# Reordered start-up (input load, first LayerNorm, first query/key split) and a retimed schedule for interleaved projections, ring uses and softmax-sum matmuls

A Trainium2 kernel in raw Bass, reviewed for correctness before it was run.

## The reference

~~~python
import numpy as np
import jax
import jax.numpy as jnp
def _softmax(x, axis=-1):
    return jax.nn.softmax(x, axis=axis)
def _gelu(x):
    return jax.nn.gelu(x, approximate=True)
def _silu(x):
    return jax.nn.silu(x)
def _sigmoid(x):
    return jax.nn.sigmoid(x)
def _layernorm(x, axis=-1, eps=1e-05):
    m = jnp.mean(x, axis=axis, keepdims=True)
    v = jnp.var(x, axis=axis, keepdims=True)
    return (x - m) / jnp.sqrt(v + eps)
def _scatter_add(tgt, idx, src, axis=0):
    return tgt.at[idx].add(src)
def _segment_sum(src, seg, n):
    return jax.ops.segment_sum(src, seg, n)
kernel_name = 'mk_adaln_d1_jaxref_r4_8c4e5a'
def setup_inputs(seed: int=0):
    np.random.seed(seed)
    _w = jnp.asarray
    def _L0_attn_setup():
        import jax, jax.numpy as jnp
        import numpy as np
        B, S, D, H, WIN = (2, 512, 256, 16, 128)
        DK = D // H
        NEG_INF = float('-inf')
        def _sliding_window_softmax(scores):
            b, h, s, _ = scores.shape
            nb = s // WIN
            causal = jnp.tril(jnp.ones((s, s), dtype=bool)).reshape(1, 1, nb, WIN, nb, WIN)
            sc = scores.reshape(b, h, nb, WIN, nb, WIN)
            sc = jnp.where(causal, sc, NEG_INF)
            m = jnp.max(sc, axis=-1, keepdims=True)
            e = jnp.exp(sc - jnp.where(jnp.isfinite(m), m, 0.0))
            e = jnp.where(causal, e, 0.0)
            denom = jnp.sum(e, axis=-1, keepdims=True)
            probs = e / jnp.where(denom == 0.0, 1.0, denom)
            return probs.reshape(b, h, s, s)
        key = jax.random.key(seed)
        ks = jax.random.split(key, 9)
        sc = 1.0 / np.sqrt(D)
        def w(k):
            return jax.random.normal(k, (D, D), jnp.float32) * sc
        def b(k):
            return jax.random.normal(k, (D,), jnp.float32) * 0.01
        return {'x': jax.random.normal(ks[0], (B, S, D), jnp.float32), 'Wq_w': w(ks[1]), 'Wq_b': b(jax.random.fold_in(ks[1], 1)), 'Wk_w': w(ks[2]), 'Wk_b': b(jax.random.fold_in(ks[2], 1)), 'Wv_w': w(ks[3]), 'Wv_b': b(jax.random.fold_in(ks[3], 1)), 'Wo_w': w(ks[4]), 'Wo_b': b(jax.random.fold_in(ks[4], 1))}
    _L0_attn_in = _L0_attn_setup()
    def _L0_ffn_setup():
        import jax, jax.numpy as jnp
        import numpy as np
        import math
        BETA = 0.9
        THRESHOLD = 1.0
        NUM_STEPS = 5
        ALPHA = 2.0
        @jax.custom_vjp
        def spike_fn(u):
            return (u > 0).astype(u.dtype)
        def _spike_fwd(u):
            return (spike_fn(u), u)
        def _spike_bwd(u, g):
            s = jnp.pi / 2.0 * ALPHA * u
            return (g * (ALPHA / 2.0) / (1.0 + s * s),)
        spike_fn.defvjp(_spike_fwd, _spike_bwd)
        key = jax.random.key(seed)
        k1, k2, k3 = jax.random.split(key, 3)
        n_embd = 256
        x = jax.random.normal(k1, (4, 512, n_embd), dtype=jnp.float32)
        W_fc = jax.random.normal(k2, (4 * n_embd, n_embd), dtype=jnp.float32) / math.sqrt(n_embd)
        W_proj = jax.random.normal(k3, (n_embd, 4 * n_embd), dtype=jnp.float32) / math.sqrt(4 * n_embd)
        return {'x': x, 'W_fc': W_fc, 'W_proj': W_proj}
    _L0_ffn_in = _L0_ffn_setup()
    _L0_c = _w((lambda *s: np.random.randn(*s).astype(np.float32) * 0.05)(8, 256))
    _L0_wmod = _w((lambda *s: np.random.randn(*s).astype(np.float32) * 0.05)(256, 6 * 256) * 256 ** (-0.5))
    _d = {'L0_attn_x': _L0_attn_in['x'], 'L0_attn_Wq_w': _L0_attn_in['Wq_w'], 'L0_attn_Wq_b': _L0_attn_in['Wq_b'], 'L0_attn_Wk_w': _L0_attn_in['Wk_w'], 'L0_attn_Wk_b': _L0_attn_in['Wk_b'], 'L0_attn_Wv_w': _L0_attn_in['Wv_w'], 'L0_attn_Wv_b': _L0_attn_in['Wv_b'], 'L0_attn_Wo_w': _L0_attn_in['Wo_w'], 'L0_attn_Wo_b': _L0_attn_in['Wo_b'], 'L0_ffn_W_fc': _L0_ffn_in['W_fc'], 'L0_ffn_W_proj': _L0_ffn_in['W_proj'], 'L0_c': _L0_c, 'L0_wmod': _L0_wmod}
    _x0 = _d['L0_attn_x']
    _d['L0_attn_x'] = jax.random.normal(jax.random.fold_in(jax.random.key(seed), 1), (8, 1024, 256), dtype=_x0.dtype)
    del _x0
    return _d
def reference(L0_attn_x, L0_attn_Wq_w, L0_attn_Wq_b, L0_attn_Wk_w, L0_attn_Wk_b, L0_attn_Wv_w, L0_attn_Wv_b, L0_attn_Wo_w, L0_attn_Wo_b, L0_ffn_W_fc, L0_ffn_W_proj, L0_c, L0_wmod):
    def _L0_attn_ref(x, Wq_w, Wq_b, Wk_w, Wk_b, Wv_w, Wv_b, Wo_w, Wo_b):
        import jax, jax.numpy as jnp
        import numpy as np
        B, S, D, H, WIN = (2, 512, 256, 16, 128)
        DK = D // H
        NEG_INF = float('-inf')
        def _sliding_window_softmax(scores):
            b, h, s, _ = scores.shape
            nb = s // WIN
            causal = jnp.tril(jnp.ones((s, s), dtype=bool)).reshape(1, 1, nb, WIN, nb, WIN)
            sc = scores.reshape(b, h, nb, WIN, nb, WIN)
            sc = jnp.where(causal, sc, NEG_INF)
            m = jnp.max(sc, axis=-1, keepdims=True)
            e = jnp.exp(sc - jnp.where(jnp.isfinite(m), m, 0.0))
            e = jnp.where(causal, e, 0.0)
            denom = jnp.sum(e, axis=-1, keepdims=True)
            probs = e / jnp.where(denom == 0.0, 1.0, denom)
            return probs.reshape(b, h, s, s)
        b, s, d = x.shape
        q = (x @ Wq_w.T + Wq_b).reshape(b, s, H, DK).transpose(0, 2, 1, 3)
        k = (x @ Wk_w.T + Wk_b).reshape(b, s, H, DK).transpose(0, 2, 1, 3)
        v = (x @ Wv_w.T + Wv_b).reshape(b, s, H, DK).transpose(0, 2, 1, 3)
        attn_scores = jnp.einsum('bhqd,bhkd->bhqk', q, k) / np.sqrt(DK)
        if WIN < s:
            attn_scores = _sliding_window_softmax(attn_scores)
        attn_probs = jax.nn.softmax(attn_scores, axis=-1)
        attn_out = jnp.einsum('bhqk,bhkd->bhqd', attn_probs, v)
        attn_out = attn_out.transpose(0, 2, 1, 3).reshape(b, s, d)
        return attn_out @ Wo_w.T + Wo_b
    def _L0_ffn_ref(x, W_fc, W_proj):
        import jax, jax.numpy as jnp
        import numpy as np
        import math
        BETA = 0.9
        THRESHOLD = 1.0
        NUM_STEPS = 5
        ALPHA = 2.0
        @jax.custom_vjp
        def spike_fn(u):
            return (u > 0).astype(u.dtype)
        def _spike_fwd(u):
            return (spike_fn(u), u)
        def _spike_bwd(u, g):
            s = jnp.pi / 2.0 * ALPHA * u
            return (g * (ALPHA / 2.0) / (1.0 + s * s),)
        spike_fn.defvjp(_spike_fwd, _spike_bwd)
        h = jnp.square(jax.nn.relu(jnp.einsum('bsd,fd->bsf', x, W_fc)))
        y = jnp.einsum('bsf,df->bsd', h, W_proj)
        def step(mem, _):
            reset = jax.lax.stop_gradient(spike_fn(mem - THRESHOLD))
            mem_new = BETA * mem + y - reset * THRESHOLD
            spk = spike_fn(mem_new - THRESHOLD)
            return (mem_new, spk)
        mem0 = jnp.zeros_like(y)
        _, spks = jax.lax.scan(step, mem0, None, length=NUM_STEPS)
        return jnp.sum(spks, axis=0) / NUM_STEPS
    x = L0_attn_x
    mod = (_silu(L0_c) @ L0_wmod).reshape(L0_c.shape[0], 6, 1, -1)
    sa, ca, ga, sb, cb, gb = (mod[:, 0], mod[:, 1], mod[:, 2], mod[:, 3], mod[:, 4], mod[:, 5])
    ga = (2 * (ga >= 0) - 1) * jnp.maximum(jnp.abs(ga), 0.25)
    gb = (2 * (gb >= 0) - 1) * jnp.maximum(jnp.abs(gb), 0.25)
    h = _layernorm(x, axis=-1) * (1 + ca) + sa
    x = x + ga * _L0_attn_ref(h, L0_attn_Wq_w, L0_attn_Wq_b, L0_attn_Wk_w, L0_attn_Wk_b, L0_attn_Wv_w, L0_attn_Wv_b, L0_attn_Wo_w, L0_attn_Wo_b)
    h = _layernorm(x, axis=-1) * (1 + cb) + sb
    x = x + gb * _L0_ffn_ref(h, L0_ffn_W_fc, L0_ffn_W_proj)
    return x
_drawn_inputs = setup_inputs
def setup_inputs(seed=0):
    import zlib
    import numpy as np
    out = dict(_drawn_inputs(seed))
    spreads = {}
    factors = {'L0_attn_Wq_w': 8.0,
     'L0_attn_Wq_b': 64.0,
     'L0_attn_Wk_w': 8.0,
     'L0_attn_Wk_b': 64.0,
     'L0_attn_Wv_w': 6.143,
     'L0_attn_Wv_b': 8.0,
     'L0_attn_Wo_w': 6.157,
     'L0_attn_Wo_b': 23.235}
    for name, (base, spread) in spreads.items():
        noise = np.random.default_rng([zlib.crc32(name.encode()), seed]).standard_normal(out[name].shape)
        drawn = base * np.exp(spread * noise) if base else spread * noise
        out[name] = jnp.asarray(drawn.astype(out[name].dtype))
    for name, factor in factors.items():
        out[name] = (out[name] * factor).astype(out[name].dtype)
    return out
~~~

## The kernel before

This version passed the check below.

Parts that the change does not touch are left out, as marked.

~~~python
from contextlib import ExitStack
import concourse.bass as bass
from concourse import mybir
F32 = mybir.dt.float32
BF16 = mybir.dt.bfloat16
ACT = mybir.ActivationFunctionType
ALU = mybir.AluOpType
AX_X = mybir.AxisListType.X
B, S, D, H, DK = 8, 1024, 256, 16, 16
FF = 4 * D
P = 128
NB = S // P
NT = D // P
NF = FF // P
QH = 4
NQ = H // QH
BANK = 512
EPS = 1e-5
MASKED = -1e30
QP = [0, 0, 0, 1, 1, 2]
KP = [0, 1, 2, 0, 1, 0]
KROWS = DK * len(QP)
VW = 32
ST_PARTS = 3
SPANS = [(0, 512), (512, 768), (768, 1024)]
UNITS = [
# ... lines 27 to 36 left out
NU = len(UNITS)
SUMMED = {(2, 0): 0, (5, 0): 1, (NU - 1, 1): 2}
NEEDS = {0: 0, 2: 1, 5: 2}
TILES = [[(7, 0)], [(6, 0), (0, 896)], [(5, 0), (1, 768)], [(4, 0), (2, 640)], [(3, 0)]]
NTILE = len(TILES)
SLOTS = 8 * NTILE
SLOT_OF = {i: 8 * t + off // P for t, tile in enumerate(TILES) for i, off in tile}
RING_HEAD = NTILE + 1
RING_S = QH * RING_HEAD
RING_MAX = QH * NTILE
RING_R = NU * QH // 2
# ... lines 48 to 57 left out
            out.append(("s", hh, t))
            if t == 1 and hh:
                out.append(("m", hh - 1, 0))
    return out + [("m", QH - 1, 0)]
RING = ring_order()
USE_HT1, USE_QK0, USE_V, USE_QK1, USE_SUM, USE_SUF = 0, 4, 8, 12, 16, 17
USES1 = 18
USE_AT, USE_O, USE_HT2, USE_F1, USE_F2 = 0, 4, 8, (12, 22), (20, 30)
USES2 = 32
SPREAD = [(10, 35), (-1, 35), (-1, 35), (-1, 35)]
EARLY_AT = {4: 1, 5: 1, 6: 2, 7: 1, NF: 3}
EARLY = sum(EARLY_AT.values())
BETWEEN = [{1: USE_HT1, 3: USE_HT1 + 1, 5: USE_HT1 + 2, 7: USE_HT1 + 3},
           {1: USE_QK0, 3: USE_QK0 + 1, 6: USE_QK0 + 2, 8: USE_QK0 + 3}]
SUMS_AT = {(2, 1): [(0, 0)], (2, 3): [(0, 1), (1, 0)], (3, 1): [(1, 1), (2, 0)], (3, 3): [(2, 1)]}
for _u in range(4, NU):
    SUMS_AT[_u, 1] = [(_u - 1, 0)]
    SUMS_AT[(_u, 3) if _u != 6 else (7, 0)] = [(_u - 1, 1)]
SUM_STEPS = {(4, 0): [("log", 0)], (4, 2): [("exp", 0)], (5, 1): [("hi", 0)], (6, 1): [("mid", 0)], (6, 2): [("copy", 1)],
             (7, 0): [("log", 1)], (7, 1): [("exp", 1)], (8, 0): [("hi", 1)], (8, 2): [("mid", 1)]}
INVERT = {4: 0, 7: 1}
PER = {
    "xin_loaded": 16, "mod1_loaded": 16, "xres_loaded": 16, "mod2_loaded": 32, "ffn_loaded": 48,
    "ln1_stats": 1, "ln1_aggr": 1, "ln1_log": 1, "ln1_exp": 1, "ln1_newton": 4, "xn1_ready": NB,
    "ln2_stats": 1, "ln2_aggr": 1, "ln2_log": 1, "ln2_exp": 1, "ln2_newton": 4, "xn2_ready": NB,
    "d1_ready": USES1, "d1_evac": USES1, "d2_ready": USES2, "d2_evac": USES2, "split0": 6, "split1": 6,
    "stored0": 32, "stored1": 32, "stack0": 384, "stack1": 384, "ring_ready": NQ * (RING_S + RING_R),
    "ring_free": NQ * (RING_MAX + RING_R), "turned": H, "max_hi": H, "max_lo": H, "st_ready": NQ * NU * QH,
    "e1_done": NQ * NU * QH, "d_ready": 3 * NQ, "d_copied": NQ, "r_log": 3 * NQ, "r_exp": 3 * NQ, "r_newton": 6 * NQ,
    "r_hi": 3 * NQ, "r_rest": 3 * NQ, "r_mid": 3 * NQ, "rp_ready": 3 * NQ, "e2_done": NQ * RING_R,
    "pv_ready": NQ, "pv_evac": 2 * NQ, "ot_ready": NQ, "o_rec": NQ, "o_norm": NQ, "v_ready": 1,
    "xres_ready": 3, "ao": 4, "x2_ready": 4, "sq_done": 16, "lif": 52, "fin": 8, "out_stored": 64,
}
C_ID, C_MQ, C_MT, C_SEL, C_DS, C_U, C_SA, C_OH, C_AB = 0, 128, 256, 384, 416, 672, 736, 864, 1888
C_END = 1890
# ... lines 93 to 114 left out
def build(nc, x, wqT, wkT, wvT, woT, bq, bk, bv, bo, wfcT, wprojT, cT, wmod, consts, out):
    mod_dram = nc.dram_tensor("mod_scratch", (B, 6 * D), F32).ap()
    part_dram = [nc.dram_tensor(f"{n}_parts", (3, D, S), BF16).ap() for n in "qk"]
    with ExitStack() as ctx:
        def sb(name, shape, dt=F32):
            return ctx.enter_context(nc.sbuf_tensor(name, shape, dt))
        def sem(name):
            return ctx.enter_context(nc.semaphore(name))
# ... lines 123 to 183 left out
        ring = [ctx.enter_context(nc.psum_tensor(f"ring{i}", [P, 2 * BANK], F32)) for i in range(2)]
        st = ctx.enter_context(nc.psum_tensor("st", [P, 2 * BANK], F32))
        dd = ctx.enter_context(nc.psum_tensor("dd", [P, 2 * BANK], F32))
# ... lines 187 to 205 left out
        def s_target(g, n):
            start, end = SPREAD[g]
            done = 0 if g else EARLY
            return min(RING_S - 1, done + max(0, (RING_S - 1 - done) * (n + 1 - start) // (end - start)))
# ... lines 210 to 221 left out
            with eng.Fori(0, B - 1) as b:
                row(b, False)
            row(B - 1, True)
        block = ctx.enter_context(nc.Block())
        @block.sync
        def _(sp):
            sp.dma_start(c_sb, consts).then_inc(consts_in, 16)
            sp.dma_start(c_T, cT).then_inc(consts_in, 16)
            sp.dma_start(wmod_sb, wmod.rearrange("(k p) n -> p k n", p=P)).then_inc(consts_in, 16)
            for t, w in ((w_q, wqT), (w_k, wkT), (w_v, wvT), (w_o, woT)):
                sp.dma_start(t[:, :, :], w.rearrange("(k p) n -> p k n", p=P)).then_inc(weights_in, 16)
            for n, v in enumerate((bq, bk)):
                sp.dma_start(b_qk[:, n, :], v).then_inc(weights_in, 16)
            for t, v in ((b_v, bv), (b_o, bo)):
                sp.dma_start(t[:, :], v.rearrange("(a n) -> a n", a=1).to_broadcast([P, D])).then_inc(weights_in, 16)
            sp.wait_ge(mod_step, 9)
            sp.dma_start(mod_dram, mod_sb).then_inc(s["out_stored"], 16)
            sp.wait_ge(s["out_stored"], 16)
            sp.wait_ge(ready, 1)
            x_rows = x.rearrange("b (t p) d -> p b t d", p=P)
            o_rows = out.rearrange("b (t p) d -> p b t d", p=P)
            mod_cols = mod_dram.rearrange("b (m n p) -> p b m n", p=P, n=3 * NT)
            mod_rows = mod_dram.rearrange("b (a c n) -> b a c n", a=2, c=3)
            def load_x(r):
                sp.dma_start(x_in[:, :, :].rearrange("p (b t) d -> p b t d", b=1), x_rows[:, bass.ds(r, 1), :, :]).then_inc(s["xin_loaded"], 16)
            def load_mod1(r):
                sp.dma_start(modc1[:, :].rearrange("p (b n) -> p b n", b=1), mod_cols[:, bass.ds(r, 1), 0, :],
                             allow_slow_non_contiguous=True).then_inc(s["mod1_loaded"], 16)
            def store_parts(r, ot):
                for t in range(2):
                    sp.wait_ge(s[f"split{ot}"], val(r, f"split{ot}", 3 * t + 3))
                    sp.dma_start(part_dram[t][:, P * ot:P * ot + P, :].rearrange("a p n -> p a n"),
                                 qk_p[:, t, :, :]).then_inc(s[f"stored{ot}"], 16)
            def load_stacks(r, g):
                f0 = QH * DK * g
                for stack, parts, dram in ((q_st, QP, part_dram[0]), (k_st, KP, part_dram[1])):
                    for n, a in enumerate(parts):
                        sp.dma_start(stack[DK * n:DK * n + DK, g % 2, :, :],
                                     dram[a, f0:f0 + QH * DK, :].rearrange("(h d) n -> d h n", h=QH),
                                     ).then_inc(s[f"stack{g % 2}"], 16)
            load_x(0)
            load_mod1(0)
            store_parts(0, 0)
            load_x(1)
            sp.wait_ge(s["stored0"], 32)
            load_stacks(0, 0)
            load_stacks(0, 1)
            store_parts(0, 1)
            def row(b, last):
                def scored(g):
                    sp.wait_ge(s["st_ready"], val(b, "st_ready", NU * QH * (g + 1)))
                if not last:
                    b_next = sp.snap(b + 1)
                    b_after = sp.snap((b + 2) % B)
                sp.dma_start(x_res[:, :, :].rearrange("p (b t) d -> p b t d", b=1), x_rows[:, bass.ds(b, 1), :, :]).then_inc(s["xres_loaded"], 16)
                sp.dma_start(modc2[:, :].rearrange("p (b n) -> p b n", b=1), mod_cols[:, bass.ds(b, 1), 1, :],
                             allow_slow_non_contiguous=True).then_inc(s["mod2_loaded"], 16)
                sp.dma_start(gates[:, :, :], mod_rows[bass.ds(b, 1), :, 2, :].to_broadcast([P, 2, D])).then_inc(s["mod2_loaded"], 16)
                if not last:
                    load_mod1(b_next)
# ... lines 282 to 287 left out
                if not last:
                    store_parts(b + 1, 0)
                    load_x(b_after)
                    stored = sp.snap(val(b + 1, "stored0", 32))
                    scored(2)
# ... lines 293 to 302 left out
                for c in range(4):
                    sp.wait_ge(s["fin"], val(b, "fin", 2 * c + 2))
                    sp.dma_start(o_rows[:, bass.ds(b, 1), 2 * c:2 * c + 2, :],
                                 acc[:, c, :].rearrange("p (b t d) -> p b t d", b=1, t=2),
                                 ).then_inc(s["out_stored"], 16)
            rows(sp, row)
            sp.wait_ge(s["out_stored"], 16 + B * PER["out_stored"])
        @block.tensor
        def _(pe):
            pe.wait_ge(consts_in, 48)
            pe.wait_ge(mod_step, 3)
            for n in range(3):
                for k in range(NT):
# ... lines 316 to 318 left out
            pe.wait_ge(weights_in, 128)
            pe.wait_ge(ready, 2)
            def take1(r, use):
                back = 1 if use < USE_V else 4
                if use >= back and not USE_V <= use < USE_V + 4:
                    pe.wait_ge(s["d1_evac"], val(r, "d1_evac", use - back + 1))
                return bank1(use)
            def take2(b, use):
# ... lines 327 to 329 left out
            def turn(take, r, use0, n, done, src, normed):
# ... lines 331 to 336 left out
                mm.then_inc(s[done], 1)
            def project_qk(r, ot, n):
                t, half = n // 2, n % 2
                ps = take1(r, (USE_QK0, USE_QK1)[ot] + n)
# ... lines 341 to 359 left out
            def behind_turned(r):
                pe.wait_ge(s["d1_evac"], val(r, "d1_evac", USE_SUM + 1))
                ps = bank1(USE_SUF)
                for g in range(NQ):
# ... lines 364 to 406 left out
            behind_turned(0)
            pe.wait_ge(s["d1_evac"], USES1)
            for n in range(RING_S):
                ring_use(0, 0, n, n, True)
# ... lines 411 to 414 left out
            def row(b, last):
                def sums(g, u, part):
                    pe.wait_ge(s["e1_done"], val(b, "e1_done", QH * (NU * g + u + 1)))
                    pieces = columns(u)
                    if len(pieces) == 1:
                        (j, qa, qb), _ = pieces[0]
                        mid = (qb - qa) // 2
                        pieces = [((j, qa, qa + mid), 0), ((j, qa + mid, qb), mid)]
                    if (u, part) == (5, 1):
                        pe.wait_ge(s["d_copied"], val(b, "d_copied", g + 1))
                    for strip, c in pieces[1:] if part else pieces[:1]:
                        for hh in range(QH):
                            mm = pe.matmul(dd[32 * hh:32 * hh + 32, strip[1]:strip[2]], d_ones[:, strip[0], :], strip_e(u, hh, c, strip),
                                           start=False, stop=False, skip_group_check=True)
                    if (u, part) in SUMMED:
                        mm.then_inc(s["d_ready"], 1)
                def one_over_sums(g, r1, u):
                    for pair in range(2):
                        r = r1 + 2 * u + pair
                        wait_ring(pe, b, *freed(r - 2, last))
                        if u in NEEDS and pair == 0:
                            pe.wait_ge(s["rp_ready"], val(b, "rp_ready", len(SPANS) * g + NEEDS[u] + 1))
                        for i in range(2):
                            hh = 2 * pair + i
                            for (j, qa, qb), c in columns(u):
                                mm = pe.matmul(ring[r % 2][:, BANK * i + c:BANK * i + c + qb - qa], sel[:, NB * hh + j:NB * hh + j + 1].to_broadcast([P, P]), r_p[:, qa:qb],
                                               start=True, stop=True, skip_group_check=True)
                        mm.then_inc(s["ring_ready"], 1)
                def outputs(g):
                    if g < len(BETWEEN) and not last:
                        pe.wait_ge(s["d1_evac"], val(b + 1, "d1_evac", 4 * g + 4))
                    for i in range(NB):
                        if i % 4 == 0:
# ... lines 448 to 450 left out
                for g in range(NQ):
                    r0, r1 = ring_base(g, last)
                    used = 0 if g else EARLY
                    for u in range(NU):
                        for hh in range(QH):
                            if r1 > r0:
                                while used < s_target(g, QH * u + hh):
                                    ring_use(b, g + 1, used, r0 + used)
                                    used += 1
                            n = QH * (NU * g + u) + hh
                            slot = st[:, BANK * (n % 2):BANK * (n % 2) + BANK]
                            if n % (NU * QH) < 2:
                                if g:
                                    pe.wait_ge(s["pv_evac"], val(b, "pv_evac", 2 * g - 1 + n % 2))
# ... lines 465 to 478 left out
                            if u == 2 and hh == 1:
                                if g:
                                    pe.wait_ge(s["o_norm"], val(b, "o_norm", g))
                                for half in range(2):
                                    pe.matmul(dd[:, BANK * half:BANK * half + BANK], seed_a[:, :], seed_b[:, BANK * half:BANK * half + BANK],
                                              start=True, stop=False, skip_group_check=True)
                            for uu, part in SUMS_AT.get((u, hh), ()):
                                sums(g, uu, part)
                    if r1 > r0:
                        ring_use(b, g + 1, RING_S - 1, r1 - 1)
                    one_over_sums(g, r1, 0)
                    for part in range(2):
                        sums(g, NU - 1, part)
                    def products(u):
                        pe.wait_ge(s["e2_done"], val(b, "e2_done", RING_R * g + 2 * (u + 1)))
                        if u == 0:
                            pe.matmul(st[:, BANK:2 * BANK], id_b[:, :], mask_t[:, P - 1:P].to_broadcast([P, BANK]),
                                      start=True, stop=False, skip_group_check=True)
                        for strip, c in columns(u):
                            for hh in range(QH):
                                mm = pe.matmul(st[32 * hh:32 * hh + 32, strip[1]:strip[2]], v1[:, strip[0], QH * g + hh, :],
                                               strip_e(u, hh, c, strip), start=(u == 0), stop=False, skip_group_check=True)
                        if u == NU - 1:
                            mm.then_inc(s["pv_ready"], 1)
                    for u in range(NU + 2):
                        if 0 < u < NU:
                            one_over_sums(g, r1, u)
                        if u == 1:
                            pe.wait_ge(s["e1_done"], val(b, "e1_done", QH * NU * (g + 1)))
                        if g < len(BETWEEN) and not last and u in BETWEEN[g]:
                            use = BETWEEN[g][u]
                            if use < USE_QK0:
                                turn(take1, b + 1, USE_HT1, use - USE_HT1, "d1_ready", x_in, "xn1_ready")
                            else:
                                project_qk(b + 1, 0, use - USE_QK0)
                        if u == 1:
                            products(0)
# ... lines 516 to 540 left out
                for half in range(2):
                    for f in range(NF):
# ... lines 543 to 549 left out
                        if half and not last and f in EARLY_AT:
                            if early == 0:
                                pe.wait_ge(s["d1_evac"], val(b + 1, "d1_evac", USES1))
                            for _ in range(EARLY_AT[f]):
                                ring_use(b + 1, 1, early, early)
# ... lines 555 to 571 left out
                            behind_turned(b + 1)
                if not last:
                    pe.wait_ge(s["d2_evac"], val(b, "d2_evac", USES2))
            rows(pe, row)
        @block.scalar
        def _(act):
            act.preload_act_table_set("natural_log_exp_and_others")
            act.wait_ge(consts_in, 48)
            act.activation(c_e, c_T, ACT.Exp, scale=-1.0).then_inc(mod_step, 1)
            act.wait_ge(ready, 1)
            def rstd_guess(r, ln):
                act.wait_ge(s[ln + "_aggr"], val(r, ln + "_aggr", 1))
                act.activation(ln_a[:, :], mv[:, :, 1], ACT.Ln, bias=eps[:, 0:1]).then_inc(s[ln + "_log"], 1)
                act.wait_ge(s[ln + "_log"], val(r, ln + "_log", 1))
                act.activation(rstd[:, :], ln_a[:, :], ACT.Exp, scale=-0.5).then_inc(s[ln + "_exp"], 1)
            def evac1(r, use):
                act.wait_ge(s["d1_ready"], val(r, "d1_ready", use + 1))
                return bank1(use)
            def evac2(b, use):
                act.wait_ge(s["d2_ready"], val(b, "d2_ready", use + 1))
                return bank2(use)
            def modulate(evac, r, use0, n, hT, modc, done):
                half, ft = n // NT, n % NT
                ps = evac(r, use0 + n)
                act.activation(hT[:, ft, BANK * half:BANK * half + BANK], ps, ACT.Identity,
                               bias=modc[:, ft:ft + 1], scale=modc[:, NT + ft:NT + ft + 1]).then_inc(s[done], 1)
            def evac_qk(r, ot, n):
                t, half = n // 2, n % 2
                cols = slice(BANK * half, BANK * half + BANK)
                if half == 0:
                    if t:
                        act.wait_ge(s[f"split{ot}"], val(r, f"split{ot}", 3))
                    elif ot:
                        act.wait_ge(s["split0"], val(r, "split0", 6))
                    if ot and not t:
                        act.wait_ge(s["stored0"], val(r, "stored0", 32))
                    elif not ot and not t and not isinstance(r, int):
                        act.wait_ge(s["stored1"], val(r, "stored1", 0))
                ps = evac1(r, (USE_QK0, USE_QK1)[ot] + n)
                act.activation(qk_f[:, cols], ps, ACT.Identity, bias=b_qk[:, t, ot:ot + 1])
                act.activation(qk_p[:, t, 0, cols], ps, ACT.Identity, bias=b_qk[:, t, ot:ot + 1]).then_inc(s["d1_evac"], 1)
            def evac_v(r, n):
                ps = evac1(r, USE_V + n)
                act.copy(v1[:, 2 * n:2 * n + 2, :, 0:DK],
                         ps.rearrange("p (i h d) -> p i h d", i=2, d=DK)).then_inc(s["d1_evac"], 1)
            def evac_behind(r):
                ps = evac1(r, USE_SUM)
                act.copy(suf_t[0:NB, :, 0:DK + 1],
                         ps[0:NB, 0:H * (DK + 1)].rearrange("i (h c) -> i h c", h=H)).then_inc(s["d1_evac"], 1)
            def evac_suf(r):
                ps = evac1(r, USE_SUF)
                act.copy(suf[:, :, :], ps.rearrange("p (g i) -> p g i", g=NQ)[:, :, 0:NB]).then_inc(s["d1_evac"], 1)
            def turned(g, n):
                hh = RING[n][1]
                act.copy(q_st[KROWS:KROWS + 16, g % 2, hh, :],
                         ring[n % 2][:, 0:BANK].bitcast(BF16)[KROWS:KROWS + 16, :]).then_inc(s["turned"], 1)
            def turned_early(r, n):
                if RING[n][0] == "m":
                    wait_ring(act, r, "ring_ready", n + 1)
                    turned(1, n)
            rstd_guess(0, "ln1")
            act.wait_ge(s["mod1_loaded"], 16)
            for n in range(4):
                modulate(evac1, 0, USE_HT1, n, hT1, modc1, "d1_evac")
            for n in range(4):
                evac_qk(0, 0, n)
            for n in range(4):
                evac_v(0, n)
            for n in range(4):
                evac_qk(0, 1, n)
            evac_behind(0)
            evac_suf(0)
            rstd_guess(1, "ln1")
            for n, use in enumerate(RING):
                if use[0] == "m":
                    act.wait_ge(s["ring_ready"], n + 1)
                    turned(0, n)
            for n in range(EARLY):
                turned_early(0, n)
            def row(b, last):
                def sum_copy(g, span):
                    cols = slice(*SPANS[span])
                    act.wait_ge(s["d_ready"], val(b, "d_ready", len(SPANS) * g + span + 1))
                    act.copy(r_b[:, cols], dd[:, cols]).then_inc(s["d_copied"], 1)
                def sum_log(g, span):
                    cols = slice(*SPANS[span])
                    if span == 1:
                        act.wait_ge(s["d_copied"], val(b, "d_copied", g + 1))
                    else:
# ... lines 661 to 674 left out
                for g in range(NQ):
                    r0, r1 = ring_base(g, last)
                    used = 0 if g else EARLY
                    for u in range(NU):
                        if g == 0 and u == 7:
                            act.wait_ge(s["out_stored"], val(b, "out_stored", 16))
                        for hh in range(QH):
                            n = QH * (NU * g + u) + hh
# ... lines 683 to 692 left out
                    if r1 > r0:
                        wait_ring(act, b, "ring_ready", r1)
                        turned(g + 1, RING_S - 1)
                    def second(u, pair):
                        wait_ring(act, b, *freed(r1 + 2 * u + pair, last))
                        v = e[:, 2 * pair:2 * pair + 2, BANK * u:BANK * u + BANK]
                        act.activation(v, v, ACT.Exp).then_inc(s["e2_done"], 1)
# ... lines 700 to 763 left out
        def _(dve):
            dve.wait_ge(mod_step, 1)
            dve.tensor_scalar(c_e, c_e, 1.0, None, ALU.add).then_inc(mod_step, 1)
            dve.wait_ge(mod_step, 2)
            dve.reciprocal(c_s, c_e).then_inc(mod_own, 1)
            dve.wait_ge(mod_own, 1)
            dve.tensor_tensor(c_s, c_s, c_T, ALU.mult).then_inc(mod_step, 1)
            dve.wait_ge(consts_in, 48)
            dve.tensor_copy(id_f[:, :], c_sb[:, C_ID:C_ID + P])
# ... lines 773 to 797 left out
            dve.tensor_scalar(gt, g_v[:, :, 2, :], 0.0, 2.0, ALU.is_ge, ALU.mult).then_inc(mod_own, 1)
            dve.scalar_tensor_tensor(out=ga, in0=g_v[:, :, 2, :], scalar=-1.0, in1=g_v[:, :, 2, :],
                                     op0=ALU.mult, op1=ALU.max).then_inc(mod_own, 1)
            dve.tensor_scalar(g_v[:, :, 1, :], g_v[:, :, 1, :], 1.0, None, ALU.add).then_inc(mod_own, 1)
            dve.wait_ge(mod_own, 7)
            dve.tensor_scalar(ga, ga, 0.25, None, ALU.max).then_inc(mod_own, 1)
            dve.wait_ge(mod_own, 8)
            dve.scalar_tensor_tensor(out=g_v[:, :, 2, :], in0=gt, scalar=-1.0, in1=ga,
                                     op0=ALU.add, op1=ALU.mult).then_inc(mod_step, 6)
            dve.wait_ge(s["out_stored"], 16)
            dve.wait_ge(mod_step, 9)
            dve.engine_nop().then_inc(ready, 2)
            def norm(r, ln, src, dst):
                normed = {"ln1": "xn1_ready", "ln2": "xn2_ready"}[ln]
                for i in range(NB):
                    if ln == "ln2":
                        dve.wait_ge(s["x2_ready"], val(r, "x2_ready", i // 2 + 1))
                    ins = dve.bn_stats(stats[:, i, :], src[:, i, :])
                ins.then_inc(s[ln + "_stats"], 1)
                dve.wait_ge(s[ln + "_stats"], val(r, ln + "_stats", 1))
                dve.memset(ln_b[:, :], 0.0)
# ... lines 819 to 821 left out
                def apply():
# ... lines 823 to 829 left out
                    dve.wait_ge(newton, val(r, ln + "_newton", 2))
                    dve.tensor_scalar(ln_b[:, :], ln_b[:, :], -0.5, 1.5, ALU.mult, ALU.add).then_inc(newton, 1)
                    dve.wait_ge(newton, val(r, ln + "_newton", 3))
                    dve.tensor_tensor(rstd[:, :], ln_b[:, :], rstd[:, :], ALU.mult).then_inc(newton, 1)
                    dve.wait_ge(newton, val(r, ln + "_newton", 4))
                    for i in range(NB):
                        dve.tensor_scalar(dst[:, i, :], src[:, i, :], mv[:, i, 0:1], rstd[:, i:i + 1],
                                          ALU.subtract, ALU.mult).then_inc(s[normed], 1)
                return apply
            def split_qk(r):
                for t in range(2):
                    f, p3 = qk_f[:, :], qk_p[:, t, :, :]
                    dve.wait_ge(s["d1_evac"], val(r, "d1_evac", USE_QK1 + 2 * t + 2))
                    dve.tensor_tensor(f, f, p3[:, 0, :], ALU.subtract).then_inc(s["split1"], 1)
                    dve.wait_ge(s["split1"], val(r, "split1", 3 * t + 1))
                    dve.tensor_copy(p3[:, 1, :], f).then_inc(s["split1"], 1)
                    dve.wait_ge(s["split1"], val(r, "split1", 3 * t + 2))
                    dve.tensor_tensor(p3[:, 2, :], f, p3[:, 1, :], ALU.subtract).then_inc(s["split1"], 1)
            def maxima(b, g, n, r, prologue=False):
                kind, hh, t = RING[n]
                head = QH * g + hh
                slot = ring[r % 2]
                if kind == "m":
                    return
                before = {name: 0 for name in first} if prologue else first
                dve.wait_ge(s["ring_ready"], before["ring_ready"] + val(b, "ring_ready", r + 1))
                if t == 0 and head >= 2:
# ... lines 857 to 860 left out
                                  negate=True).then_inc(s["ring_free"], 1)
                if t == NTILE - 1:
                    dve.wait_ge(s["ring_free"], before["ring_free"] + val(b, "ring_free", freed(r, False)[1]))
                    dve.tensor_copy(maxp[:, hh % 2, :, 0], negmax[:, hh % 2, :]).then_inc(s["max_hi"], 1)
                    dve.wait_ge(s["max_hi"], val(b, "max_hi", head + 1))
                    dve.tensor_tensor(maxp[:, hh % 2, :, 1], negmax[:, hh % 2, :], maxp[:, hh % 2, :, 0],
                                      ALU.subtract).then_inc(s["max_lo"], 1)
            dve.wait_ge(s["xin_loaded"], 16)
            norm(0, "ln1", x_in, x_in)()
            split_qk(0)
            dve.wait_ge(s["xin_loaded"], 32)
            norm(1, "ln1", x_in, x_in)()
            for n in range(RING_S):
                maxima(0, 0, n, n, True)
            for n in range(EARLY):
                maxima(0, 1, n, n)
            def row(b, last):
                def evac_products(g):
                    dve.wait_ge(s["pv_ready"], val(b, "pv_ready", g + 1))
                    for half in range(2):
                        cols = slice(BANK * half, BANK * half + BANK)
                        dve.tensor_tensor(o_t[:, cols].rearrange("p (i n) -> p i n", n=P), st[:, cols].rearrange("p (i n) -> p i n", n=P),
                                          suf[:, g, 4 * half:4 * half + 4].unsqueeze(2).to_broadcast([P, 4, P]),
                                          ALU.add).then_inc(s["pv_evac"], 1)
                def divide_outputs(g):
                    dve.wait_ge(s["ot_ready"], val(b, "ot_ready", g + 1))
# ... lines 887 to 893 left out
                def invert(g, span):
# ... lines 895 to 899 left out
                    dve.scalar_tensor_tensor(out=r_b[:, cols], in0=r_b[:, cols], scalar=2.0, in1=r_a[:, cols],
                                             op0=ALU.subtract, op1=ALU.mult).then_inc(s["r_newton"], 1)
                for g in range(NQ):
                    r0, r1 = ring_base(g, last)
                    used = 0 if g else EARLY
                    for u in range(NU):
# ... lines 906 to 911 left out
                        if u in INVERT:
                            invert(g, INVERT[u])
                    for u in range(NU):
                        for pair in range(2):
                            if (u, pair) == (2, 0):
                                invert(g, 2)
                            r = r1 + 2 * u + pair
                            wait_ring(dve, b, "ring_ready", r + 1)
                            v = e[:, 2 * pair:2 * pair + 2, BANK * u:BANK * u + BANK]
                            dve.tensor_tensor(v, ring[r % 2][:, :].rearrange("p (i n) -> p i n", i=2), v,
                                              ALU.mult).then_inc(s["ring_free"], 1)
                    evac_products(g)
                divide_outputs(NQ - 1)
                for n in range(4):
                    t2 = tok[:, 2 * n:2 * n + 2, :]
                    dve.wait_ge(s["d2_evac"], val(b, "d2_evac", USE_O + n + 1))
                    if n == 0:
                        dve.wait_ge(s["mod2_loaded"], val(b, "mod2_loaded", 32))
                    dve.tensor_tensor(t2, t2, gates[:, 0:1, :].to_broadcast([P, 2, D]), ALU.mult).then_inc(s["ao"], 1)
                    if n == 0:
                        dve.wait_ge(s["xres_ready"], val(b, "xres_ready", 3))
                    dve.wait_ge(s["ao"], val(b, "ao", n + 1))
                    dve.tensor_tensor(x_res[:, 2 * n:2 * n + 2, :], x_res[:, 2 * n:2 * n + 2, :], t2, ALU.add).then_inc(s["x2_ready"], 1)
                norm(b, "ln2", x_res, tok)()
                if not last:
                    split_qk(b + 1)
                    dve.wait_ge(s["xin_loaded"], val(b + 2, "xin_loaded", 16))
                    norm(b + 2, "ln1", x_in, x_in)()
                for n in range(4):
                    if n == 2 and not last:
                        for k in range(EARLY):
                            maxima(b + 1, 1, k, k)
                    cols = slice(BANK * (n % 2), BANK * (n % 2) + BANK)
                    y, a = n1[:, n, :], acc[:, n, :]
                    dve.wait_ge(s["d2_evac"], val(b, "d2_evac", USE_F2[n // 2] + n % 2 + 1))
# ... lines 947 to 961 left out
        def _(pool):
            pool.wait_ge(ready, 1)
            pool.wait_ge(weights_in, 128)
            def bias_v(r):
                pool.wait_ge(s["d1_evac"], val(r, "d1_evac", USE_V + 4))
                bb = b_v[:, :].rearrange("p (h d) -> p h d", d=DK)
                for i in range(NB):
                    vv = v1[:, i, :, 0:DK]
                    ins = pool.tensor_tensor(vv, vv, bb, ALU.add)
                ins.then_inc(s["v_ready"], 1)
            def split_qk(r):
                for t in range(2):
                    f, p3 = qk_f[:, :], qk_p[:, t, :, :]
                    pool.wait_ge(s["d1_evac"], val(r, "d1_evac", USE_QK0 + 2 * t + 2))
                    pool.tensor_tensor(p3[:, 1, :], f, p3[:, 0, :], ALU.subtract).then_inc(s["split0"], 1)
                    pool.wait_ge(s["split0"], val(r, "split0", 3 * t + 1))
                    pool.tensor_tensor(f, f, p3[:, 0, :], ALU.subtract).then_inc(s["split0"], 1)
                    pool.wait_ge(s["split0"], val(r, "split0", 3 * t + 2))
                    pool.tensor_tensor(p3[:, 2, :], f, p3[:, 1, :], ALU.subtract).then_inc(s["split0"], 1)
            split_qk(0)
            bias_v(0)
            def row(b, last):
                def split_inverses(g):
                    for span, cols in enumerate(SPANS):
                        cols = slice(*cols)
                        n = len(SPANS) * g + span + 1
                        pool.wait_ge(s["r_hi"], val(b, "r_hi", n))
                        pool.tensor_tensor(r_a[:, cols], r_b[:, cols], r_h[:, cols], ALU.add).then_inc(s["r_rest"], 1)
                        pool.wait_ge(s["r_mid"], val(b, "r_mid", n))
# ... lines 991 to 1000 left out
                if not last:
                    split_qk(b + 1)
                split_inverses(2)
                split_inverses(3)
# ... lines 1005 to 1018 left out
def kernel(**inputs):
# ... lines 1020 to 1034 left out
    args = [nc.dram_tensor(k, v.shape, F32, kind="ExternalInput").ap() for k, v in arrays.items()]
    out = nc.dram_tensor("out_0", (B, S, D), F32, kind="ExternalOutput").ap()
# ... lines 1037 to 1040 left out
~~~

## The change

The change shortens the start-up. Image 0's input load and LayerNorm run beside the modulation set-up instead of behind `ready`. Image 0's first query/key split goes to VectorE, and image 1's LayerNorm moves behind the first ring of maxima. In the steady loop, two of the next image's projections are issued one unit earlier, the first group's ring uses start slightly later, and the last column-sum matmuls alternate with the first reciprocal broadcasts so that TensorE waits less.

~~~diff
--- before.py
+++ after.py
@@ -63,13 +63,13 @@
 USE_HT1, USE_QK0, USE_V, USE_QK1, USE_SUM, USE_SUF = 0, 4, 8, 12, 16, 17
 USES1 = 18
 USE_AT, USE_O, USE_HT2, USE_F1, USE_F2 = 0, 4, 8, (12, 22), (20, 30)
 USES2 = 32
-SPREAD = [(10, 35), (-1, 35), (-1, 35), (-1, 35)]
+SPREAD = [(12, 35), (-1, 35), (-1, 35), (-1, 35)]
 EARLY_AT = {4: 1, 5: 1, 6: 2, 7: 1, NF: 3}
 EARLY = sum(EARLY_AT.values())
 BETWEEN = [{1: USE_HT1, 3: USE_HT1 + 1, 5: USE_HT1 + 2, 7: USE_HT1 + 3},
-           {1: USE_QK0, 3: USE_QK0 + 1, 6: USE_QK0 + 2, 8: USE_QK0 + 3}]
+           {0: USE_QK0, 2: USE_QK0 + 1, 6: USE_QK0 + 2, 8: USE_QK0 + 3}]
 SUMS_AT = {(2, 1): [(0, 0)], (2, 3): [(0, 1), (1, 0)], (3, 1): [(1, 1), (2, 0)], (3, 3): [(2, 1)]}
 for _u in range(4, NU):
     SUMS_AT[_u, 1] = [(_u - 1, 0)]
     SUMS_AT[(_u, 3) if _u != 6 else (7, 0)] = [(_u - 1, 1)]
@@ -227,8 +227,12 @@
         def _(sp):
             sp.dma_start(c_sb, consts).then_inc(consts_in, 16)
             sp.dma_start(c_T, cT).then_inc(consts_in, 16)
             sp.dma_start(wmod_sb, wmod.rearrange("(k p) n -> p k n", p=P)).then_inc(consts_in, 16)
+            x_rows = x.rearrange("b (t p) d -> p b t d", p=P)
+            def load_x(r):
+                sp.dma_start(x_in[:, :, :].rearrange("p (b t) d -> p b t d", b=1), x_rows[:, bass.ds(r, 1), :, :]).then_inc(s["xin_loaded"], 16)
+            load_x(0)
             for t, w in ((w_q, wqT), (w_k, wkT), (w_v, wvT), (w_o, woT)):
                 sp.dma_start(t[:, :, :], w.rearrange("(k p) n -> p k n", p=P)).then_inc(weights_in, 16)
             for n, v in enumerate((bq, bk)):
                 sp.dma_start(b_qk[:, n, :], v).then_inc(weights_in, 16)
@@ -236,15 +240,11 @@
                 sp.dma_start(t[:, :], v.rearrange("(a n) -> a n", a=1).to_broadcast([P, D])).then_inc(weights_in, 16)
             sp.wait_ge(mod_step, 9)
             sp.dma_start(mod_dram, mod_sb).then_inc(s["out_stored"], 16)
             sp.wait_ge(s["out_stored"], 16)
-            sp.wait_ge(ready, 1)
-            x_rows = x.rearrange("b (t p) d -> p b t d", p=P)
             o_rows = out.rearrange("b (t p) d -> p b t d", p=P)
             mod_cols = mod_dram.rearrange("b (m n p) -> p b m n", p=P, n=3 * NT)
             mod_rows = mod_dram.rearrange("b (a c n) -> b a c n", a=2, c=3)
-            def load_x(r):
-                sp.dma_start(x_in[:, :, :].rearrange("p (b t) d -> p b t d", b=1), x_rows[:, bass.ds(r, 1), :, :]).then_inc(s["xin_loaded"], 16)
             def load_mod1(r):
                 sp.dma_start(modc1[:, :].rearrange("p (b n) -> p b n", b=1), mod_cols[:, bass.ds(r, 1), 0, :],
                              allow_slow_non_contiguous=True).then_inc(s["mod1_loaded"], 16)
             def store_parts(r, ot):
@@ -258,10 +258,10 @@
                     for n, a in enumerate(parts):
                         sp.dma_start(stack[DK * n:DK * n + DK, g % 2, :, :],
                                      dram[a, f0:f0 + QH * DK, :].rearrange("(h d) n -> d h n", h=QH),
                                      ).then_inc(s[f"stack{g % 2}"], 16)
-            load_x(0)
             load_mod1(0)
+            sp.wait_ge(ready, 1)
             store_parts(0, 0)
             load_x(1)
             sp.wait_ge(s["stored0"], 32)
             load_stacks(0, 0)
@@ -427,10 +427,10 @@
                             mm = pe.matmul(dd[32 * hh:32 * hh + 32, strip[1]:strip[2]], d_ones[:, strip[0], :], strip_e(u, hh, c, strip),
                                            start=False, stop=False, skip_group_check=True)
                     if (u, part) in SUMMED:
                         mm.then_inc(s["d_ready"], 1)
-                def one_over_sums(g, r1, u):
-                    for pair in range(2):
+                def one_over_sums(g, r1, u, pairs=(0, 1)):
+                    for pair in pairs:
                         r = r1 + 2 * u + pair
                         wait_ring(pe, b, *freed(r - 2, last))
                         if u in NEEDS and pair == 0:
                             pe.wait_ge(s["rp_ready"], val(b, "rp_ready", len(SPANS) * g + NEEDS[u] + 1))
@@ -485,11 +485,12 @@
                             for uu, part in SUMS_AT.get((u, hh), ()):
                                 sums(g, uu, part)
                     if r1 > r0:
                         ring_use(b, g + 1, RING_S - 1, r1 - 1)
-                    one_over_sums(g, r1, 0)
-                    for part in range(2):
-                        sums(g, NU - 1, part)
+                    one_over_sums(g, r1, 0, (0,))
+                    sums(g, NU - 1, 0)
+                    one_over_sums(g, r1, 0, (1,))
+                    sums(g, NU - 1, 1)
                     def products(u):
                         pe.wait_ge(s["e2_done"], val(b, "e2_done", RING_R * g + 2 * (u + 1)))
                         if u == 0:
                             pe.matmul(st[:, BANK:2 * BANK], id_b[:, :], mask_t[:, P - 1:P].to_broadcast([P, BANK]),
@@ -577,9 +578,8 @@
         def _(act):
             act.preload_act_table_set("natural_log_exp_and_others")
             act.wait_ge(consts_in, 48)
             act.activation(c_e, c_T, ACT.Exp, scale=-1.0).then_inc(mod_step, 1)
-            act.wait_ge(ready, 1)
             def rstd_guess(r, ln):
                 act.wait_ge(s[ln + "_aggr"], val(r, ln + "_aggr", 1))
                 act.activation(ln_a[:, :], mv[:, :, 1], ACT.Ln, bias=eps[:, 0:1]).then_inc(s[ln + "_log"], 1)
                 act.wait_ge(s[ln + "_log"], val(r, ln + "_log", 1))
@@ -629,8 +629,9 @@
                 if RING[n][0] == "m":
                     wait_ring(act, r, "ring_ready", n + 1)
                     turned(1, n)
             rstd_guess(0, "ln1")
+            act.wait_ge(ready, 1)
             act.wait_ge(s["mod1_loaded"], 16)
             for n in range(4):
                 modulate(evac1, 0, USE_HT1, n, hT1, modc1, "d1_evac")
             for n in range(4):
@@ -640,15 +641,15 @@
             for n in range(4):
                 evac_qk(0, 1, n)
             evac_behind(0)
             evac_suf(0)
-            rstd_guess(1, "ln1")
             for n, use in enumerate(RING):
                 if use[0] == "m":
                     act.wait_ge(s["ring_ready"], n + 1)
                     turned(0, n)
             for n in range(EARLY):
                 turned_early(0, n)
+            rstd_guess(1, "ln1")
             def row(b, last):
                 def sum_copy(g, span):
                     cols = slice(*SPANS[span])
                     act.wait_ge(s["d_ready"], val(b, "d_ready", len(SPANS) * g + span + 1))
@@ -803,11 +804,8 @@
             dve.tensor_scalar(ga, ga, 0.25, None, ALU.max).then_inc(mod_own, 1)
             dve.wait_ge(mod_own, 8)
             dve.scalar_tensor_tensor(out=g_v[:, :, 2, :], in0=gt, scalar=-1.0, in1=ga,
                                      op0=ALU.add, op1=ALU.mult).then_inc(mod_step, 6)
-            dve.wait_ge(s["out_stored"], 16)
-            dve.wait_ge(mod_step, 9)
-            dve.engine_nop().then_inc(ready, 2)
             def norm(r, ln, src, dst):
                 normed = {"ln1": "xn1_ready", "ln2": "xn2_ready"}[ln]
                 for i in range(NB):
                     if ln == "ln2":
@@ -835,17 +833,17 @@
                     for i in range(NB):
                         dve.tensor_scalar(dst[:, i, :], src[:, i, :], mv[:, i, 0:1], rstd[:, i:i + 1],
                                           ALU.subtract, ALU.mult).then_inc(s[normed], 1)
                 return apply
-            def split_qk(r):
+            def split_qk(r, ot):
                 for t in range(2):
                     f, p3 = qk_f[:, :], qk_p[:, t, :, :]
-                    dve.wait_ge(s["d1_evac"], val(r, "d1_evac", USE_QK1 + 2 * t + 2))
-                    dve.tensor_tensor(f, f, p3[:, 0, :], ALU.subtract).then_inc(s["split1"], 1)
-                    dve.wait_ge(s["split1"], val(r, "split1", 3 * t + 1))
-                    dve.tensor_copy(p3[:, 1, :], f).then_inc(s["split1"], 1)
-                    dve.wait_ge(s["split1"], val(r, "split1", 3 * t + 2))
-                    dve.tensor_tensor(p3[:, 2, :], f, p3[:, 1, :], ALU.subtract).then_inc(s["split1"], 1)
+                    dve.wait_ge(s["d1_evac"], val(r, "d1_evac", (USE_QK0, USE_QK1)[ot] + 2 * t + 2))
+                    dve.tensor_tensor(f, f, p3[:, 0, :], ALU.subtract).then_inc(s[f"split{ot}"], 1)
+                    dve.wait_ge(s[f"split{ot}"], val(r, f"split{ot}", 3 * t + 1))
+                    dve.tensor_copy(p3[:, 1, :], f).then_inc(s[f"split{ot}"], 1)
+                    dve.wait_ge(s[f"split{ot}"], val(r, f"split{ot}", 3 * t + 2))
+                    dve.tensor_tensor(p3[:, 2, :], f, p3[:, 1, :], ALU.subtract).then_inc(s[f"split{ot}"], 1)
             def maxima(b, g, n, r, prologue=False):
                 kind, hh, t = RING[n]
                 head = QH * g + hh
                 slot = ring[r % 2]
@@ -866,15 +864,19 @@
                     dve.tensor_tensor(maxp[:, hh % 2, :, 1], negmax[:, hh % 2, :], maxp[:, hh % 2, :, 0],
                                       ALU.subtract).then_inc(s["max_lo"], 1)
             dve.wait_ge(s["xin_loaded"], 16)
             norm(0, "ln1", x_in, x_in)()
-            split_qk(0)
-            dve.wait_ge(s["xin_loaded"], 32)
-            norm(1, "ln1", x_in, x_in)()
+            dve.wait_ge(s["out_stored"], 16)
+            dve.wait_ge(mod_step, 9)
+            dve.engine_nop().then_inc(ready, 2)
+            split_qk(0, 0)
+            split_qk(0, 1)
             for n in range(RING_S):
                 maxima(0, 0, n, n, True)
             for n in range(EARLY):
                 maxima(0, 1, n, n)
+            dve.wait_ge(s["xin_loaded"], 32)
+            norm(1, "ln1", x_in, x_in)()
             def row(b, last):
                 def evac_products(g):
                     dve.wait_ge(s["pv_ready"], val(b, "pv_ready", g + 1))
                     for half in range(2):
@@ -933,9 +935,9 @@
                     dve.wait_ge(s["ao"], val(b, "ao", n + 1))
                     dve.tensor_tensor(x_res[:, 2 * n:2 * n + 2, :], x_res[:, 2 * n:2 * n + 2, :], t2, ALU.add).then_inc(s["x2_ready"], 1)
                 norm(b, "ln2", x_res, tok)()
                 if not last:
-                    split_qk(b + 1)
+                    split_qk(b + 1, 1)
                     dve.wait_ge(s["xin_loaded"], val(b + 2, "xin_loaded", 16))
                     norm(b + 2, "ln1", x_in, x_in)()
                 for n in range(4):
                     if n == 2 and not last:
@@ -977,9 +979,8 @@
                     pool.wait_ge(s["split0"], val(r, "split0", 3 * t + 1))
                     pool.tensor_tensor(f, f, p3[:, 0, :], ALU.subtract).then_inc(s["split0"], 1)
                     pool.wait_ge(s["split0"], val(r, "split0", 3 * t + 2))
                     pool.tensor_tensor(p3[:, 2, :], f, p3[:, 1, :], ALU.subtract).then_inc(s["split0"], 1)
-            split_qk(0)
             bias_v(0)
             def row(b, last):
                 def split_inverses(g):
                     for span, cols in enumerate(SPANS):
~~~

## The check

The check is the build for the chip, then a run in the instruction-level simulator with its race detector on. The run must end, and the outputs must be finite and agree with the reference within bounds. The ways it can end:

A. it passes
B. a data race: two accesses to the same memory (SBUF, PSUM or DRAM) that nothing orders, a PSUM bank conflict among them
C. a semaphore race: a wait that different increments can meet, or an increment or clear that is not ordered with a wait and can change what the wait sees
D. deadlock or hang: instructions wait on each other for ever, whether the build finds the cycle, the simulator stops, or the run times out
E. NaN or inf turns up in an output or on the way
F. wrong values: finite, but they differ from the reference by more than the check allows
G. a read of memory that was never written or still holds another tile's data, or an access out of bounds
H. the build refuses the kernel: no space, an operand or instruction that the hardware rules do not allow, or a check of the builder such as low-precision accumulation
I. the chip stops the program with an error

## The review, before the run

**Early `load_x(0)` and `norm(0)`.** This is the place that deserves the least trust.
- `c_sb`, `c_T`, `wmod_sb` and `mod_sb` are passed to DMAs without a slice, so they look like views of larger buffers. `ready` also waits for `out_stored`, which looks like a release of scratch.
- The load now runs before that release. `x_in` holds 2048 floats per partition and the constants need 1890, so an overlap would fit and would be a race. The declarations are not shown.
- Otherwise `norm(0)` writes only `stats`, `mv`, `ln_b`, `rstd` and `x_in`, and ACT writes `ln_a` and `rstd`. All are indexed as ordinary tensors.
- `wait_ge(ready, 1)` stays ahead of `store_parts`, ACT's modulation and Pool. PE still waits for 2.
- `eps` is read before `ready`. DVE appears to do all the set-up, because Pool starts with a `ready` wait. `ln1_aggr` comes later in DVE's program order, so it covers that write.

**Start-up cycle check.**
- DVE waits for `ln1_exp` before it raises `ready`. ACT's `rstd_guess(0)` now stands before ACT's own `ready` wait, so there is no cycle.
- `mod_step` reaches 1+1+1+6 = 9 before `norm(0)`, so SP can store `mod_sb` and load `modc1` independently. `load_mod1(0)` still follows `wait_ge(s["out_stored"], 16)`.

**`split0` changes producer for image 0.**
- DVE adds six increments for image 0, and Pool adds six for each later image. SP waits for 3 and 6, ACT for 3 and 6, and the totals are unchanged.
- Pool's first increment follows `d1_evac` of image 1. ACT produces that after waiting for `split0` at 6 in `evac_qk(0, 1, 0)`, so the two producers are ordered.
- `qk_f` and `qk_p` reuse is covered. ACT waits for `split0` 3 before t=1, and for 6 plus `stored0` 32 before the second half.
- The DVE form (subtract, copy, subtract) gives the same three bf16 parts as Pool's form.
- `bias_v(0)` still waits for `USE_V + 4`.

**`norm(1)` moved behind the maxima.**
- ACT's `rstd_guess(1)` moves behind `turned_early`, which matches DVE's new order.
- The EARLY = 8 ring uses need the stacks, PE, DVE maxima and ACT's turned copies. None of these needs image 1's norm.
- `load_x(1)` follows `store_parts(0, 0)`, hence the last transposes of image 0. `xn1_ready` for image 1 is first needed in row 0.

**`BETWEEN[1]` with keys 0 and 2.**
- The PE loop starts at u=0, so key 0 is reached. It comes ahead of the explicit `e1_done` wait at u=1.
- `sums(g, NU - 1, 0)` already waited for QH·(9g+9), the same count, so ACT's log of span 0 at (4, 0) is ordered before the write.
- PSUM is fully taken by ring (4 banks), `st` (2) and `dd` (2). `bank1` for uses below 8 must be `dd` bank 0, since `st` holds products and bank 1 holds span 2.
- `take1` waits for the previous evacuation. At u=2 that is use 4, issued at u=0 after `one_over_sums(0)`.
- The ACT side is not shown. If it indexes `BETWEEN` directly, it follows. It would stall only if its first evacuation needed unit 3 or later, or if it used a shifted key that skips 0.
- The `stored1` wait refers to the previous image, stored in the previous row or the prologue.

**Split `one_over_sums(g, r1, 0, ...)`.**
- Ring order stays pair 0 then pair 1. `NEEDS` is checked at pair 0, ahead of both reads of `r_p`.
- `sums(8, 0)` needs only first-pass exponentials, which ACT issues before it turns the last ring use.
- DVE overwrites unit 0 of `e` while PE reads unit 8. The sums of units 0 to 7 are already issued.
- `d_ready` still follows the final sum.

**`SPREAD` 12.** The target at n=35 is 8 + 15·24//23 = 23 = RING_S−1. At n=11 it is still 8. It never decreases, and the visible caller goes through `s_target`, so the ring-use order is the same.

**Shapes, numerics, initialisation.** No shape, dtype or accumulation changes apart from the split, and no new unwritten read is visible.

A 81%, B 7%, C 2%, D 6%, E 0.5%, F 1.5%, G 1%, H 0.5%, I 0.5%.

Forecast: A

## The result

The version passed the check.

## Which parts matter

Each of these was run through the same check:

- the change without its part at lines 240 to 264 (from `sp.wait_ge(ready, 1)`) of the kernel before: failed with a data race ("RaceCondition: Single-core race (core 0) / READ(x_in) without proper synchronization with prior op WRITE(x_in) that updates xin_loaded to 32, but this READ only waited on xin_loaded >= 16. The prior op is SDMA packets on HWDGE queue of SP (qSPDynamicHW) engines 0,1,2,3,4,5,6,7,8,9,10,11,12,13,14,15 (#13 on engine 0). / Prior Instruction I-68 :  SP DMACopy wait:S[ready]>=1 out=[dt.float32@x_in_set:[[2048, 128], [256, 8], [1, 256]]] in=[dt.float32@in_x_set:[[256, 128], [32768, 8], [1, 256]]] queue=qSPDynamicHW mode=Copy oob_is_err=True cce_op=AluOpType.byp")

## Why

The version passed with the race detector on, and one run with a part left out shows how narrow one place is. The other slips named below are marked "not run".

**The input load.** `load_x(0)` moves from behind `sp.wait_ge(ready, 1)` to just after the constant loads, and the old call is deleted.
- The new text issues `load_x(0)`, `load_x(1)` and seven `load_x(b_after)` calls in the rows that are not last. That is nine loads, or 144 increments.
- DVE's waits are 16, 32 and then `val(b + 2, "xin_loaded", 16)`, which is 144 when b is 6. Loads and waits match one to one.
- The run without the part at lines 240 to 264 kept the early load and also got back the late one. Image 0 was loaded twice, and the second load, `DMACopy wait:S[ready]>=1`, took `xin_loaded` to 32.
- It failed with a race on `x_in`, because a read had "only waited on xin_loaded >= 16".
- The message does not name the reader. DVE's reads in `norm(0)` come before `ready` is raised, so TensorE's transposes of `x_in` are the likely one.

**The load against the scratch.** The declarations are left out. The race detector found no unordered sharing between `x_in` and the constant buffers, and the outputs agree.

**`ready` behind `norm(0)`.** DVE raises `ready` only after `norm(0, "ln1", x_in, x_in)()`, whose last step reads `rstd`. ACT produces `rstd` in `rstd_guess(0, "ln1")`, which now stands ahead of ACT's `act.wait_ge(ready, 1)`. With the old order ACT would stand at that wait, ahead of `rstd_guess`. DVE would stand in the norm, ahead of `engine_nop().then_inc(ready, 2)`, and each would wait for the other (not run).

**`norm(1)` behind the maxima.** ACT's `rstd_guess(1, "ln1")` moves behind the turned copies in the same way. Left in its old place, ACT would wait there for `ln1_aggr`, ahead of its turned copies. DVE would still be in the maxima, ahead of `norm(1)`, and those need ring uses that depend on the copies (not run).

**`x_in` reuse.** `load_x(1)` follows `store_parts(0, 0)`, which waits for `split0` at 6. DVE's last three of these increments follow a `d1_evac` wait of 8, and the transposes are uses 0 to 3. So they are finished.

**Two producers of `split0`.** DVE adds six for image 0. Pool's `split_qk(0)` is removed, and Pool starts with image 1. ACT waits for `val(r, "split0", 6)` before the second half of image 0, so Pool's increments come after DVE's. Keeping Pool's call would give twelve for one image (not run). Both forms compute the same three bf16 parts.

**`BETWEEN[1]` at u = 0.** The projection now comes ahead of the explicit `e1_done` wait at u = 1. `sums(g, NU - 1, 0)` has already waited for QH·(9g + 9), which is the same count. ACT's evacuation schedule is left out, and the pass shows that it works with the moved keys.

**Alternated sums.** Pair 0 still precedes pair 1. `sums(g, NU - 1, 0)` waits only for first-pass exponentials, and these do not depend on pair 1. `d_ready` still follows the second part.

**`SPREAD`.** The target starts at 8 and ends at 8 + 15·24//23 = 23.

The evidence does not settle whether each of the other parts is needed or safe alone. It also does not show that the version is faster.

## On a chip

The pass shows nothing about speed, and it comes from a simulator. The Trainium skill's page "DMA: Bandwidth & Descriptors" says that completion need not be in issue order and that only the full count means that the data has landed. In the code, DVE waits for 16, 32 and further whole multiples on `xin_loaded`, with one load per step; no chip run is shown.

## The review in hindsight

The forecast was right. The steps that decided it were the start-up cycle check ("ACT's `rstd_guess(0)` now stands before ACT's own `ready` wait, so there is no cycle") and the count for `split0`. For the moved projection, it noticed that `sums(g, NU - 1, 0)` had already waited for the same `e1_done` count.

There is one real gap. The review put its least trust in the early load, but only for a possible overlap with the constants. It never counted `xin_loaded` loads against waits, and the run with a part left out failed on exactly that count. Nine loads against waits of 16 to 144 can be counted from the printed calls, and would have settled the count, though not the doubt about the overlap.

## What to carry to other kernels

When a load is moved earlier, check that the old call is gone, and count every load on its semaphore against every wait over all trips. One load too many lets each later wait pass one load early, and it rewrites a buffer that may already hold results worked out in place; the run with the second load ended in a race. Only the full completion count of a DMA means that its data has landed, so each wait should name the total for its own load. Where loads share a semaphore, check also that a load which a wait does not count is not issued before the counted ones have landed, because its early increments can fill the earlier count.
